# Start-up path of the fused attention and FFN block: finer input loads with their own semaphores, reordered prologue work on the tensor and scalar engines, per-chunk waits on h_t, and filler matmuls between prologue steps

A Trainium2 kernel in raw Bass, reviewed for correctness before it was run.

## The reference

~~~python
import numpy as np
import jax
import jax.numpy as jnp
def _softmax(x, axis=-1):
    return jax.nn.softmax(x, axis=axis)
def _gelu(x):
    return jax.nn.gelu(x, approximate=True)
def _silu(x):
    return jax.nn.silu(x)
def _sigmoid(x):
    return jax.nn.sigmoid(x)
def _layernorm(x, axis=-1, eps=1e-05):
    m = jnp.mean(x, axis=axis, keepdims=True)
    v = jnp.var(x, axis=axis, keepdims=True)
    return (x - m) / jnp.sqrt(v + eps)
def _scatter_add(tgt, idx, src, axis=0):
    return tgt.at[idx].add(src)
def _segment_sum(src, seg, n):
    return jax.ops.segment_sum(src, seg, n)
kernel_name = 'mk_adaln_d1_jaxref_r4_1b4b87'
def setup_inputs(seed: int=0):
    np.random.seed(seed)
    _w = jnp.asarray
    def _L0_attn_setup():
        import jax, jax.numpy as jnp
        import numpy as np
        H = 16
        def _wkv(k, v, time_decay, time_first):
            decay = jnp.exp(-jnp.exp(time_decay.astype(jnp.float32)))
            first = jnp.exp(time_first.astype(jnp.float32))
            w = jnp.exp(jnp.clip(k.astype(jnp.float32), -10.0, 10.0))
            w = w.at[:, 0].multiply(first)
            wt = jnp.swapaxes(w, 0, 1)
            vt = jnp.swapaxes(v.astype(jnp.float32), 0, 1)
            def step(carry, inp):
                num, den = carry
                w_t, v_t = inp
                num = decay * num + w_t * v_t
                den = decay * den + w_t
                return ((num, den), num / (den + 1e-06))
            B, _, _, S = k.shape
            init = (jnp.zeros((B, H, S), jnp.float32), jnp.zeros((B, H, S), jnp.float32))
            _, wkv = jax.lax.scan(step, init, (wt, vt))
            return jnp.swapaxes(wkv, 0, 1).astype(k.dtype)
        key = jax.random.key(seed)
        ks = jax.random.split(key, 5)
        B, T, C = (4, 512, 512)
        S = C // H
        g = 0.5 * (6.0 / (C + C)) ** 0.5 * 3.0 ** 0.5
        x = jax.random.normal(ks[0], (B, T, C), dtype=jnp.float32)
        Wk = jax.random.uniform(ks[1], (C, C), jnp.float32, -g, g)
        Wv = jax.random.uniform(ks[2], (C, C), jnp.float32, -g, g)
        Wr = jax.random.uniform(ks[3], (C, C), jnp.float32, -g, g)
        Wo = jax.random.uniform(ks[4], (C, C), jnp.float32, -g, g)
        time_decay = jnp.full((H, S), -5.0, dtype=jnp.float32)
        time_first = jnp.zeros((H, S), dtype=jnp.float32)
        return {'x': x, 'Wk': Wk, 'Wv': Wv, 'Wr': Wr, 'Wo': Wo, 'time_decay': time_decay, 'time_first': time_first}
    _L0_attn_in = _L0_attn_setup()
    def _L0_ffn_setup():
        import jax, jax.numpy as jnp
        import numpy as np
        GROUP_SIZE = 64
        def ternary_quant(w_fp32, g=GROUP_SIZE):
            w = w_fp32.astype(jnp.bfloat16)
            w_g = w.reshape(-1, g)
            scale = jnp.clip(jnp.mean(jnp.abs(w_g), axis=-1, keepdims=True), 1e-08, None)
            q = jnp.clip(jnp.round(w_g / scale), -1, 1)
            w_hat = (q * scale).reshape(w.shape)
            return w + jax.lax.stop_gradient(w_hat - w)
        def rms_norm(x):
            eps = jnp.finfo(x.dtype).eps.astype(jnp.float32)
            xf = x.astype(jnp.float32)
            inv = jax.lax.rsqrt(jnp.mean(xf * xf, axis=-1, keepdims=True) + eps)
            return (xf * inv).astype(x.dtype)
        key = jax.random.key(seed)
        k1, k2, k3 = jax.random.split(key, 3)
        B, S, D = (2, 512, 512)
        H = 4 * D
        x = jax.random.normal(k1, (B, S, D), dtype=jnp.float32).astype(jnp.bfloat16)
        w_gate_up = jax.random.normal(k2, (2 * H, D), dtype=jnp.float32) * 0.02
        w_proj = jax.random.normal(k3, (D, H), dtype=jnp.float32) * 0.02
        return {'x': x, 'w_gate_up': w_gate_up, 'w_proj': w_proj}
    _L0_ffn_in = _L0_ffn_setup()
    _L0_c = _w((lambda *s: np.random.randn(*s).astype(np.float32) * 0.05)(8, 512))
    _L0_wmod = _w((lambda *s: np.random.randn(*s).astype(np.float32) * 0.05)(512, 6 * 512) * 512 ** (-0.5))
    _d = {'L0_attn_x': _L0_attn_in['x'], 'L0_attn_Wk': _L0_attn_in['Wk'], 'L0_attn_Wv': _L0_attn_in['Wv'], 'L0_attn_Wr': _L0_attn_in['Wr'], 'L0_attn_Wo': _L0_attn_in['Wo'], 'L0_attn_time_decay': _L0_attn_in['time_decay'], 'L0_attn_time_first': _L0_attn_in['time_first'], 'L0_ffn_w_gate_up': _L0_ffn_in['w_gate_up'], 'L0_ffn_w_proj': _L0_ffn_in['w_proj'], 'L0_c': _L0_c, 'L0_wmod': _L0_wmod}
    _x0 = _d['L0_attn_x']
    _d['L0_attn_x'] = jax.random.normal(jax.random.fold_in(jax.random.key(seed), 1), (8, 512, 512), dtype=_x0.dtype)
    del _x0
    return _d
def reference(L0_attn_x, L0_attn_Wk, L0_attn_Wv, L0_attn_Wr, L0_attn_Wo, L0_attn_time_decay, L0_attn_time_first, L0_ffn_w_gate_up, L0_ffn_w_proj, L0_c, L0_wmod):
    def _L0_attn_ref(x, Wk, Wv, Wr, Wo, time_decay, time_first):
        import jax, jax.numpy as jnp
        import numpy as np
        H = 16
        def _wkv(k, v, time_decay, time_first):
            decay = jnp.exp(-jnp.exp(time_decay.astype(jnp.float32)))
            first = jnp.exp(time_first.astype(jnp.float32))
            w = jnp.exp(jnp.clip(k.astype(jnp.float32), -10.0, 10.0))
            w = w.at[:, 0].multiply(first)
            wt = jnp.swapaxes(w, 0, 1)
            vt = jnp.swapaxes(v.astype(jnp.float32), 0, 1)
            def step(carry, inp):
                num, den = carry
                w_t, v_t = inp
                num = decay * num + w_t * v_t
                den = decay * den + w_t
                return ((num, den), num / (den + 1e-06))
            B, _, _, S = k.shape
            init = (jnp.zeros((B, H, S), jnp.float32), jnp.zeros((B, H, S), jnp.float32))
            _, wkv = jax.lax.scan(step, init, (wt, vt))
            return jnp.swapaxes(wkv, 0, 1).astype(k.dtype)
        B, T, C = x.shape
        S = C // H
        k = (x @ Wk.T).reshape(B, T, H, S)
        v = (x @ Wv.T).reshape(B, T, H, S)
        r = (x @ Wr.T).reshape(B, T, H, S)
        wkv = _wkv(k, v, time_decay, time_first)
        rwkv = (jax.nn.sigmoid(r) * wkv).reshape(B, T, C)
        return rwkv @ Wo.T
    def _L0_ffn_ref(x, w_gate_up, w_proj):
        import jax, jax.numpy as jnp
        import numpy as np
        GROUP_SIZE = 64
        def ternary_quant(w_fp32, g=GROUP_SIZE):
            w = w_fp32.astype(jnp.bfloat16)
            w_g = w.reshape(-1, g)
            scale = jnp.clip(jnp.mean(jnp.abs(w_g), axis=-1, keepdims=True), 1e-08, None)
            q = jnp.clip(jnp.round(w_g / scale), -1, 1)
            w_hat = (q * scale).reshape(w.shape)
            return w + jax.lax.stop_gradient(w_hat - w)
        def rms_norm(x):
            eps = jnp.finfo(x.dtype).eps.astype(jnp.float32)
            xf = x.astype(jnp.float32)
            inv = jax.lax.rsqrt(jnp.mean(xf * xf, axis=-1, keepdims=True) + eps)
            return (xf * inv).astype(x.dtype)
        wq_gu = ternary_quant(w_gate_up)
        gu = jnp.einsum('bsd,hd->bsh', x, wq_gu)
        gate, up = jnp.split(gu, 2, axis=-1)
        h = jax.nn.silu(gate) * up
        hn = rms_norm(h)
        wq_p = ternary_quant(w_proj)
        return jnp.einsum('bsh,dh->bsd', hn, wq_p)
    x = L0_attn_x
    mod = (_silu(L0_c) @ L0_wmod).reshape(L0_c.shape[0], 6, 1, -1)
    sa, ca, ga, sb, cb, gb = (mod[:, 0], mod[:, 1], mod[:, 2], mod[:, 3], mod[:, 4], mod[:, 5])
    ga = (2 * (ga >= 0) - 1) * jnp.maximum(jnp.abs(ga), 0.25)
    gb = (2 * (gb >= 0) - 1) * jnp.maximum(jnp.abs(gb), 0.25)
    h = _layernorm(x, axis=-1) * (1 + ca) + sa
    x = x + ga * _L0_attn_ref(h, L0_attn_Wk, L0_attn_Wv, L0_attn_Wr, L0_attn_Wo, L0_attn_time_decay, L0_attn_time_first)
    h = _layernorm(x, axis=-1) * (1 + cb) + sb
    x = x + gb * _L0_ffn_ref(h, L0_ffn_w_gate_up, L0_ffn_w_proj)
    return x
_drawn_inputs = setup_inputs
def setup_inputs(seed=0):
    import zlib
    import numpy as np
    out = dict(_drawn_inputs(seed))
    spreads = {'L0_attn_time_decay': (-5.0, 0.6), 'L0_attn_time_first': (0.0, 0.8)}
    factors = {'L0_attn_Wk': 2.849, 'L0_attn_Wr': 5.723}
    for name, (base, spread) in spreads.items():
        noise = np.random.default_rng([zlib.crc32(name.encode()), seed]).standard_normal(out[name].shape)
        drawn = base * np.exp(spread * noise) if base else spread * noise
        out[name] = jnp.asarray(drawn.astype(out[name].dtype))
    for name, factor in factors.items():
        out[name] = (out[name] * factor).astype(out[name].dtype)
    return out
~~~

## The kernel before

This version passed the check below.

Parts that the change does not touch are left out, as marked.

~~~python
import math
from contextlib import ExitStack
import concourse.bass as bass
from concourse import mybir
F32 = mybir.dt.float32
F32R = mybir.dt.float32r
BF16 = mybir.dt.bfloat16
ALU = mybir.AluOpType
ACT = mybir.ActivationFunctionType
P = 128
B = 8
T = 512
D = 512
HID = 2048
KD = D // P
TT = T // P
GROUP = 64
NJ = HID // P
N_GU = KD * (2 * HID // 512)
N_PIECES = N_GU + NJ
PPB = N_PIECES // B
LN_EPS = 1e-5
DEN_EPS = 1e-6
W_MIN, W_MAX = math.exp(-10.0), math.exp(10.0)
RMS_EPS = 2.0 ** -23
SCALE_MIN = 1.0011717677116394e-08
TERNARY_EDGE = 257.0 / 512.0
SA, CA, GA, SB, CB, GB = range(6)
COL_SA, COL_CA, COL_SB, COL_CB = (4 * n for n in range(4))
def piece_gu(k, h):
    return k * (2 * HID // 512) + h // 512, h % 512
def attn_ffn_block(nc, x, w_attn, pieces, c_t, wmod, decay_in, first_in, out):
    gates_dram = nc.dram_tensor("gates_scratch", (2, B, D), F32, kind="Internal").ap()
    x2_dram = nc.dram_tensor("x2_scratch", (B, T, D), F32, kind="Internal").ap()
    x_v = x.rearrange("b (t p) d -> b p t d", p=P)
    x2_v = x2_dram.rearrange("b (t p) d -> b p t d", p=P)
    out_v = out.rearrange("b (t p) d -> b p t d", p=P)
    w_attn_v = w_attn.rearrange("w (k p) n -> w p k n", p=P)
    wmod_v = wmod.rearrange("(k p) (m n) -> m p k n", p=P, n=D)
    with ExitStack() as ctx:
        def sem(name):
            return ctx.enter_context(nc.semaphore(name))
        def keep(name, shape, dt, stack=ctx):
            return stack.enter_context(nc.sbuf_tensor(name, shape, dt))
        bank = [ctx.enter_context(nc.psum_tensor(f"bank{n}", [P, 512], F32)) for n in range(8)]
        with ExitStack() as early:
# ... lines 47 to 50 left out
            keep("gap1", [P, 4, 512], F32, early)
            wmod_sb = keep("wmod_sb", [P, 6, KD, 512], F32, early)
        wq = keep("wq", [P, N_PIECES, 512], F32R)
        xn = keep("xn", [P, TT, D], F32)
        h_t = keep("h_t", [P, KD, T], F32)
        rw = [keep(f"rw{n}", [P, KD, T], F32) for n in range(2)]
        xres = keep("xres", [P, TT, D], F32)
        mod_cols = keep("mod_cols", [P, 16, B], F32)
        ident = keep("ident", [P, P], F32)
        group_mean = keep("group_mean", [P, P], BF16)
        ones = keep("ones", [P, 4], F32)
        minus_half = keep("minus_half", [P, TT], F32)
        decay = keep("decay", [P, KD], F32)
        first = keep("first", [P, KD], F32)
        c_cols = keep("c_cols", [P, KD, B], F32)
        c_silu = keep("c_silu", [P, KD, B], F32)
        ln_st = keep("ln_st", [P, TT, 6], F32)
        ln_mv = keep("ln_mv", [P, 5, TT], F32)
# ... lines 69 to 73 left out
        phase1 = ExitStack()
        wa = keep("wa", [P, 4, KD, D], F32, phase1)
        kw = keep("kw", [P, 2, T], F32, phase1)
        er = keep("er", [P, 2, T], F32, phase1)
# ... lines 78 to 82 left out
        q_abs = keep("q_abs", [P, 2, 512], BF16, phase1)
        q_sign = keep("q_sign", [P, 2, 512], BF16, phase1)
        q_scale = keep("q_scale", [P, 2, 512], BF16, phase1)
        q_mask = keep("q_mask", [P, 2, 512], BF16, phase1)
        q_mean = keep("q_mean", [P, 512], BF16, phase1)
        q_val = keep("q_val", [P, 2, 512], BF16, phase1)
        yt1 = keep("yt1", [P, D], F32, phase1)
        ga_rows = keep("ga_rows", [P, D], F32, phase1)
        phase1.close()
        phase2 = ExitStack()
        h2 = [keep(f"h2_{n}", [P, 2, KD, T], F32R, phase2) for n in range(2)]
        h2f = keep("h2f", [P, 2, T], F32, phase2)
        sg = keep("sg", [P, 2, T], F32, phase2)
        hid = keep("hid", [P, 2, T], F32, phase2)
        hid_s = keep("hid_s", [P, 2, 2, T], F32R, phase2)
        hid_sq = keep("hid_sq", [P, 2, T], F32, phase2)
        ssq = keep("ssq", [P, 2, T], F32, phase2)
        gb_rows = keep("gb_rows", [P, D], F32, phase2)
        phase2.close()
        x2 = [h_t, rw[0]]
        yt2 = xres
        cols_in = sem("cols_in")
        wmod_in = [sem(f"wmod_in{n}") for n in range(6)]
        wa_in = [sem(f"wa_in{n}") for n in range(4)]
        raw_in = [sem(f"raw_in{n}") for n in range(2)]
        xn_in = sem("xn_in")
        xres_in = sem("xres_in")
        gates_out = sem("gates_out")
        ga_in = sem("ga_in")
        x2_out = sem("x2_out")
        x2_in = sem("x2_in")
        gb_in = sem("gb_in")
        out_out = sem("out_out")
        consts = sem("consts")
        ident_zero = sem("ident_zero")
        mean_zero = sem("mean_zero")
        silu_c = sem("silu_c")
        decay1 = sem("decay1")
        decay_ready = sem("decay_ready")
        mod_filled = sem("mod_filled")
        mod_read = sem("mod_read")
        gate_step = sem("gate_step")
        ln_stats = sem("ln_stats")
        ln_step = sem("ln_step")
        ln_var = sem("ln_var")
        ln_rstd = sem("ln_rstd")
        xn_ready = sem("xn_ready")
        t1_filled = sem("t1_filled")
        ht_ready = sem("ht_ready")
        kvr_filled = sem("kvr_filled")
        exp_ready = sem("exp_ready")
# ... lines 134 to 170 left out
        KVR_BANKS = [(0, 1, 2), (4, 5, 6)]
        WO_BANKS = (2, 0, 1, 2)
        WO_BANKS_END = (7, 4, 5, 6)
        T1_BANKS = (4, 5, 6, 7)
        MEAN_BANK = 3
        def batches(eng, one):
            one(0, 0, True, False)
            with eng.Fori(0, B // 2 - 1) as pair:
                one(pair * 2 + 1, 1, False, False)
                one(pair * 2 + 2, 0, False, False)
            one(B - 1, 1, False, True)
        def at(i):
            return bass.ds(i, 1)
        PER_BATCH = NJ + 3
        def slot_chunk(i, j, is_first, is_last):
            before = 1 if (j >= 2 or is_first) else 0
            if not is_last:
                before += (j > 11) + (j > 13)
            return i * PER_BATCH + (1 + j + before)
        def slot_ssq(i):
            return i * PER_BATCH + 3
        def slot_rows(i, half):
            return i * PER_BATCH + (14 if half == 0 else 17)
        SLOT_SSQ_END = B * PER_BATCH + 1 - 2
        block = ctx.enter_context(nc.Block())
        @block.sync
        def _(sp):
            sp.dma_start(c_cols[:], c_t).then_inc(cols_in, 16)
            sp.dma_start(decay[:], decay_in).then_inc(cols_in, 16)
            sp.dma_start(first[:], first_in).then_inc(cols_in, 16)
            sp.dma_start(wmod_sb[:, SA], wmod_v[SA]).then_inc(wmod_in[SA], 16)
            sp.dma_start(xn[:], x_v[0]).then_inc(xn_in, 16)
            sp.dma_start(wmod_sb[:, CA], wmod_v[CA]).then_inc(wmod_in[CA], 16)
            for w in range(3):
                sp.dma_start(wa[:, w], w_attn_v[w]).then_inc(wa_in[w], 16)
            for q in range(2):
                sp.dma_start(raw[:, q], pieces[q]).then_inc(raw_in[q], 16)
            for m in (SB, CB, GA, GB):
                sp.dma_start(wmod_sb[:, m], wmod_v[m]).then_inc(wmod_in[m], 16)
            sp.dma_start(wa[:, 3], w_attn_v[3]).then_inc(wa_in[3], 16)
            sp.dma_start(xres[:], x_v[0]).then_inc(xres_in, 16)
            def rows_of(rows, i):
                return rows[i] if isinstance(i, int) else rows[at(i)].rearrange("a p t d -> p (a t) d")
            def tile_of(rows, i, t):
                return rows[i, :, t] if isinstance(i, int) else rows[at(i), :, t].rearrange("a p d -> p (a d)")
            def gate_of(g, i):
                row = gates_dram[g, i:i + 1, :] if isinstance(i, int) else gates_dram[g, at(i), :]
                return row.broadcast_to([P, D])
            def load_pieces(i, is_last):
                for n in range(PPB):
                    if is_last and n + 2 >= PPB:
                        break
                    sp.wait_ge(sign_ready, i * PPB + n + 1)
                    if isinstance(i, int):
                        src = pieces[i * PPB + n + 2]
                    else:
# ... lines 227 to 232 left out
            def attention(i, parity, is_first, is_last):
                if not is_last:
                    sp.wait_ge(t1_filled, (i + 1) * KD)
                    sp.dma_start(xn[:], rows_of(x_v, i + 1)).then_inc(xn_in, 16)
                load_pieces(i, is_last)
                if is_first:
# ... lines 239 to 248 left out
                sp.wait_ge(x2_out, i * TT * 16)
                sp.dma_start(xres[:], rows_of(x_v, i)).then_inc(xres_in, 16)
                sp.wait_ge(y_read, (i + 1) * TT)
                sp.dma_start(ga_rows[:], gate_of(0, i)).then_inc(ga_in, 16)
            batches(sp, attention)
            store_x2(B - 1)
            sp.wait_ge(x2_out, B * TT * 16)
            sp.wait_ge(wq_ready, N_PIECES)
            sp.dma_start(gb_rows[:], gate_of(1, 0)).then_inc(gb_in, 16)
            def store_out(i, parity):
                for t in range(TT):
                    sp.wait_ge(out_ready, i * TT + t + 1)
                    sp.dma_start(tile_of(out_v, i, t), x2[parity][:, t]).then_inc(out_out, 16)
            def ffn(i, parity, is_first, is_last):
                if not is_first:
                    sp.wait_ge(out_read, i * TT)
                    sp.dma_start(gb_rows[:], gate_of(1, i)).then_inc(gb_in, 16)
                    store_out(i - 1, 1 - parity)
                    if not is_last:
                        sp.wait_ge(out_out, i * TT * 16)
                if not is_last:
                    sp.dma_start(x2[1 - parity][:], rows_of(x2_v, i + 1)).then_inc(x2_in, 16)
            batches(sp, ffn)
            store_out(B - 1, 1)
            sp.wait_ge(out_out, B * TT * 16)
        @block.tensor
        def _(pe):
            def modulation(m, into, filled):
                pe.wait_ge(wmod_in[m], 16)
                for k in range(KD):
                    mm = nc.tensor.matmul(bank[into][0:B, :], c_silu[:, k, :], wmod_sb[:, m, k, :],
                                          start=(k == 0), stop=(k == KD - 1))
                mm.then_inc(filled, 1)
            def mod_columns(row, into):
                for c in range(2 * KD):
                    mm = nc.tensor.transpose(bank[into][:, c * B:(c + 1) * B],
                                             mod_rows[0:B, row + c // KD, (c % KD) * P:(c % KD + 1) * P],
                                             ident[0:B, 0:B])
                mm.then_inc(mod_filled, 1)
            def transpose_rows(k, into):
                for t in range(TT):
                    mm = nc.tensor.transpose(bank[into][:, t * P:(t + 1) * P], xn[:, t, k * P:(k + 1) * P], ident[:])
                return mm
            def rows_1(b):
                for k in range(KD):
                    transpose_rows(k, T1_BANKS[k]).then_inc(t1_filled, 1)
            def mean_of_groups(i, n):
                pe.wait_ge(abs_ready, i * PPB + n + 1)
                if not (isinstance(i, int) and i == 0 and n == 0):
                    pe.wait_ge(mean_read, i * PPB + n)
                nc.tensor.matmul(bank[MEAN_BANK][:], group_mean[:], q_abs[:, n % 2, :],
                                 start=True, stop=True).then_inc(mean_filled, 1)
            def project_out(i, parity, t, banks=WO_BANKS):
                for k in range(KD):
                    mm = nc.tensor.matmul(bank[banks[t]][:], rw[parity][:, k, t * P:(t + 1) * P], wa[:, 3, k, :],
                                          start=(k == 0), stop=(k == KD - 1))
                mm.then_inc(y_filled, 1)
            def attention(i, parity, is_first, is_last):
                pe.wait_ge(ht_ready, (i + 1) * KD)
                for c in range(KD):
                    if c >= 2:
                        pe.wait_ge(kv_read, i * KD + c - 1)
                        pe.wait_ge(er_ready, i * KD + c - 1)
                    for w in range(3):
                        if is_first and c == 0 and w == 0:
                            pe.wait_ge(mod_read, 3)
                        if is_first and c == 0:
                            pe.wait_ge(wa_in[w], 16)
                        if c == 0 and not is_first:
                            pe.wait_ge(y_read, (i - 1) * TT + w + 2)
                        for k in range(KD):
                            mm = nc.tensor.matmul(bank[KVR_BANKS[c % 2][w]][:], wa[:, w, k, c * P:(c + 1) * P],
                                                  h_t[:, k, :], start=(k == 0), stop=(k == KD - 1))
                        mm.then_inc(kvr_filled, 1)
                        tile = 3 * c + w
                        if tile % 2 == 1:
                            mean_of_groups(i, tile // 2)
                pe.wait_ge(kv_read, i * KD + 3)
                pe.wait_ge(er_ready, i * KD + 3)
                if is_first:
                    modulation(SB, WO_BANKS[0], y_filled)
                    modulation(CB, WO_BANKS[1], y_filled)
                    modulation(GA, WO_BANKS[2], y_filled)
                    pe.wait_ge(y_read, 2)
                    pe.wait_ge(mean_read, PPB)
                    mod_columns(2, MEAN_BANK)
                    pe.wait_ge(kv_read, (i + 1) * KD)
                    pe.wait_ge(er_ready, (i + 1) * KD)
                    pe.wait_ge(xn_ready, (i + 2) * TT)
                    rows_1(i + 1)
                    pe.wait_ge(y_read, 1)
                    modulation(GB, WO_BANKS[3], y_filled)
                    pe.wait_ge(mod_read, 4)
                    return
                pe.wait_ge(rw_ready, i * KD)
                if is_last:
                    project_out(i - 1, 1 - parity, 0, WO_BANKS_END)
                    pe.wait_ge(kv_read, (i + 1) * KD)
                    pe.wait_ge(er_ready, (i + 1) * KD)
                    for t in range(1, TT):
                        project_out(i - 1, 1 - parity, t, WO_BANKS_END)
                    return
                project_out(i - 1, 1 - parity, 0)
                project_out(i - 1, 1 - parity, 1)
                pe.wait_ge(kv_read, (i + 1) * KD)
                pe.wait_ge(er_ready, (i + 1) * KD)
                pe.wait_ge(xn_ready, (i + 2) * TT)
                rows_1(i + 1)
                project_out(i - 1, 1 - parity, 2)
                pe.wait_ge(y_read, i * TT + 1)
                project_out(i - 1, 1 - parity, 3)
            pe.wait_ge(silu_c, 1)
            pe.wait_ge(consts, 5)
            modulation(SA, 0, mod_filled)
            modulation(CA, 1, mod_filled)
            pe.wait_ge(xn_ready, TT)
            rows_1(0)
            pe.wait_ge(mod_read, 2)
            mod_columns(0, 2)
            batches(pe, attention)
            def wait_pair(s):
                pe.wait_ge(pair_read, s - 1)
            def rows_2(s, parity, half):
                transpose_rows(2 * half, 2 * parity)
                transpose_rows(2 * half + 1, 2 * parity + 1).then_inc(pair_filled, 1)
            def up(s, sp_, parity, j):
                wait_pair(s)
                for g in range(2):
                    for k in range(KD):
                        q, col = piece_gu(k, g * HID + j * P)
                        for part in range(2):
                            mm = nc.tensor.matmul(bank[2 * sp_ + g][:], wq[:, q, col:col + P], h2[parity][:, part, k, :],
                                                  start=(k == 0 and part == 0), stop=(k == KD - 1 and part == 1))
                mm.then_inc(pair_filled, 1)
            def down_tile(j, buf, t):
                for part in range(2):
                    mm = nc.tensor.matmul(bank[4 + t][:], hid_s[:, buf, part, t * P:(t + 1) * P], wq[:, N_GU + j, :],
                                          start=(j == 0 and part == 0), stop=(j == NJ - 1 and part == 1))
                return mm
            def down(i, j):
                pe.wait_ge(lo_ready, i * NJ + j + 1)
                for t in range(TT):
# ... lines 391 to 395 left out
            def sum_squares(i, s, sp_, parity):
                wait_pair(s)
                pe.wait_ge(ssq_ready, (i + 1) * (NJ - 1))
                for t in range(TT):
                    mm = nc.tensor.matmul(bank[2 * sp_][:, t:t + 1], ssq[:, parity, t * P:(t + 1) * P], ones[:, 0:1],
                                          start=True, stop=True)
                mm.then_inc(pair_filled, 1)
            pe.wait_ge(rw_ready, B * KD)
# ... lines 404 to 434 left out
                        rows_2(slot_rows(i, half), (parity + (14, 17)[half]) % 2, half)
            batches(pe, ffn)
            for t in range(TT):
                if t == TT - 1:
                    sum_squares(B - 1, SLOT_SSQ_END, SLOT_SSQ_END % 2, 1)
                for j in (NJ - 2, NJ - 1):
                    if t == 0:
                        pe.wait_ge(lo_ready, (B - 1) * NJ + j + 1)
                    mm = down_tile(j, j % 2, t)
                mm.then_inc(out_filled, 1)
        def mod_col(col, b):
            return mod_cols[:, col, b:b + 1] if isinstance(b, int) else mod_cols[:, col, at(b)]
        def wait_hid_used(eng, i, j, is_first):
            if j >= 2:
                eng.wait_ge(h_used, i * (NJ - 1) + j - 1)
            elif not is_first:
                if j == 0:
                    eng.wait_ge(h_used, i * (NJ - 1))
                else:
                    eng.wait_ge(out_filled, i * TT)
        @block.scalar
        def _(act):
            act.wait_ge(cols_in, 48)
            nc.scalar.activation(c_silu[:], c_cols[:], ACT.Silu).then_inc(silu_c, 1)
            nc.scalar.activation(decay[:], decay[:], ACT.Exp).then_inc(decay1, 1)
            nc.scalar.activation(first[:], first[:], ACT.Exp).then_inc(decay_ready, 1)
            act.wait_ge(decay1, 1)
            nc.scalar.activation(decay[:], decay[:], ACT.Exp, scale=-1.0).then_inc(decay_ready, 1)
            def modulate(b, k):
                act.wait_ge(t1_filled, b * KD + k + 1)
                nc.scalar.activation(h_t[:, k, :], bank[T1_BANKS[k]][:], ACT.Identity,
                                     scale=mod_col(COL_CA + k, b), bias=mod_col(COL_SA + k, b)
                                     ).then_inc(ht_ready, 1)
            def abs_and_sign(i, n):
                act.wait_ge(raw_in[n % 2], (i * (PPB // 2) + n // 2 + 1) * 16)
                if not (isinstance(i, int) and i == 0 and n < 2):
                    act.wait_ge(wq_ready, i * PPB + n - 1)
                nc.scalar.activation(q_abs[:, n % 2, :], raw[:, n % 2, :], ACT.Abs).then_inc(abs_ready, 1)
                nc.scalar.activation(q_sign[:, n % 2, :], raw[:, n % 2, :], ACT.Sign).then_inc(sign_ready, 1)
            act.wait_ge(mod_read, 3)
            for k in range(KD):
                modulate(0, k)
            abs_and_sign(0, 0)
            def attention(i, parity, is_first, is_last):
                for c in range(KD):
                    for w in range(3):
                        if w == 0:
                            act.wait_ge(kvr_filled, i * 12 + 3 * c + 1)
                            if not (is_first and c < 2):
                                act.wait_ge(kv_read, i * KD + c - 1)
                            nc.scalar.activation(kw[:, c % 2, :], bank[KVR_BANKS[c % 2][0]][:],
                                                 ACT.Exp).then_inc(exp_ready, 1)
                        if w == 2:
                            act.wait_ge(kvr_filled, i * 12 + 3 * c + 3)
                            if not (is_first and c < 2):
                                act.wait_ge(prod_done, i * KD + c - 1)
                            nc.scalar.activation(er[:, c % 2, :], bank[KVR_BANKS[c % 2][2]][:], ACT.Exp,
                                                 scale=-1.0).then_inc(er_ready, 1)
                        tile = 3 * c + w
                        if tile % 2 == 1:
                            n = tile // 2
                            act.wait_ge(mean_filled, i * PPB + n + 1)
                            if not (is_first and n == 0):
                                act.wait_ge(scale_ready, i * PPB + n)
                            nc.scalar.activation(q_mean[:], bank[MEAN_BANK][:], ACT.Copy).then_inc(mean_read, 1)
                            if n + 1 < PPB:
                                abs_and_sign(i, n + 1)
                            elif not is_last:
                                abs_and_sign(i + 1, 0)
                if not is_last:
                    for k in range(KD):
                        modulate(i + 1, k)
            batches(act, attention)
            def rows_hi(b, half, parity):
                for k in (2 * half, 2 * half + 1):
                    act.wait_ge(h2f_ready, b * KD + k + 1)
                    nc.scalar.activation(h2[parity][:, 0, k, :], h2f[:, k % 2, :], ACT.Copy).then_inc(hi2_ready, 1)
            rows_hi(0, 0, 0)
            rows_hi(0, 1, 0)
            act.wait_ge(wq_ready, N_PIECES)
            def ffn(i, parity, is_first, is_last):
                for j in range(NJ):
                    s = slot_chunk(i, j, is_first, is_last)
                    sp_ = (parity + slot_chunk(0, j, is_first, is_last)) % 2
                    act.wait_ge(pair_filled, s + 1)
                    nc.scalar.activation(sg[:, j % 2, :], bank[2 * sp_][:], ACT.Silu).then_inc(silu_ready, 1)
                    act.wait_ge(pair_read, s + 1)
                    wait_hid_used(act, i, j, is_first)
                    nc.scalar.activation(hid_s[:, j % 2, 0, :], hid[:, j % 2, :], ACT.Copy).then_inc(hi_ready, 1)
                    if j == 0:
                        nc.scalar.activation(ssq[:, parity, :], hid[:, 0, :], ACT.Square).then_inc(sq_ready, 1)
                    else:
                        if j == 1 and not is_first:
                            act.wait_ge(ssq_ready, i * (NJ - 1))
                        if j >= 3:
                            act.wait_ge(ssq_ready, i * (NJ - 1) + j - 2)
                        nc.scalar.activation(hid_sq[:, j % 2, :], hid[:, j % 2, :], ACT.Square).then_inc(sq_ready, 1)
                    if not is_last and j in (11, 13):
                        rows_hi(i + 1, (j - 11) // 2, 1 - parity)
            batches(act, ffn)
        @block.vector
        def _(dve):
            nc.vector.memset(minus_half[:], -0.5).then_inc(consts, 1)
            nc.vector.memset(ones[:], 1.0).then_inc(consts, 1)
            nc.vector.memset(group_mean[:], 0.0).then_inc(mean_zero, 1)
            dve.wait_ge(mean_zero, 1)
            nc.vector.memset(group_mean[0:GROUP, 0:GROUP], 1.0 / GROUP).then_inc(consts, 1)
            nc.vector.memset(group_mean[GROUP:P, GROUP:P], 1.0 / GROUP).then_inc(consts, 1)
            def take_part(row, into, filled, count, read):
                dve.wait_ge(filled, count)
                nc.vector.tensor_scalar(mod_rows[0:B, row, :], bank[into][0:B, :], float(row % 2), None,
                                        ALU.add).then_inc(read, 1)
            def take_columns(col, into, count):
                dve.wait_ge(mod_filled, count)
                nc.vector.tensor_copy(mod_cols[:, col:col + 2 * KD, :].rearrange("p c b -> p (c b)"),
                                      bank[into][:, 0:2 * KD * B]).then_inc(mod_read, 1)
            def stats(b, rows):
                for t in range(TT):
                    nc.vector.bn_stats(ln_st[:, t, :], rows[:, t, :]).then_inc(ln_stats, 1)
                mean_e, m2_e, mean_o, m2_o = (ln_st[:, :, n] for n in (1, 2, 4, 5))
                dve.wait_ge(ln_stats, (b + 1) * TT)
                nc.vector.tensor_tensor(ln_mv[:, 0, :], mean_e, mean_o, ALU.add).then_inc(ln_step, 1)
                nc.vector.tensor_tensor(ln_mv[:, 1, :], mean_e, mean_o, ALU.subtract).then_inc(ln_step, 1)
                nc.vector.tensor_tensor(ln_mv[:, 2, :], m2_e, m2_o, ALU.add).then_inc(ln_step, 1)
                dve.wait_ge(ln_step, b * 6 + 3)
                nc.vector.tensor_scalar(ln_mean[:], ln_mv[:, 0, :], 0.5, None, ALU.mult).then_inc(ln_step, 1)
                nc.vector.scalar_tensor_tensor(out=ln_mv[:, 3, :], in0=ln_mv[:, 1, :], scalar=0.25,
                                               in1=ln_mv[:, 1, :], op0=ALU.mult, op1=ALU.mult).then_inc(ln_step, 1)
                nc.vector.tensor_scalar(ln_mv[:, 4, :], ln_mv[:, 2, :], 1.0 / D, LN_EPS,
                                        ALU.mult, ALU.add).then_inc(ln_step, 1)
                dve.wait_ge(ln_step, b * 6 + 6)
                nc.vector.tensor_tensor(ln_ve[:], ln_mv[:, 3, :], ln_mv[:, 4, :], ALU.add).then_inc(ln_var, 1)
            def normalize(b, rows):
                dve.wait_ge(ln_rstd, b + 1)
                for t in range(TT):
                    nc.vector.tensor_scalar(xn[:, t, :], rows[:, t, :], ln_mean[:, t:t + 1], rstd[:, t:t + 1],
                                            ALU.subtract, ALU.mult).then_inc(xn_ready, 1)
            dve.wait_ge(xn_in, 16)
            stats(0, xn)
            take_part(0, 0, mod_filled, 1, mod_read)
            normalize(0, xn)
            take_part(1, 1, mod_filled, 2, mod_read)
            take_columns(COL_SA, 2, 3)
            dve.wait_ge(decay_ready, 2)
            def clip(i, c):
                dve.wait_ge(exp_ready, i * KD + c + 1)
                nc.vector.tensor_scalar(kw[:, c % 2, :], kw[:, c % 2, :], W_MIN, W_MAX,
                                        ALU.max, ALU.min).then_inc(clip_done, 1)
            def recur(i, c):
                n = i * KD + c + 1
                dve.wait_ge(clip_done, n)
                nc.vector.tensor_tensor(kw[:, c % 2, 0:1], kw[:, c % 2, 0:1], first[:, c:c + 1],
                                        ALU.mult).then_inc(first_done, 1)
                dve.wait_ge(first_done, n)
                nc.vector.tensor_tensor_scan(den[:], decay[:, c:c + 1].to_broadcast([P, T]), kw[:, c % 2, :], 0.0,
                                             ALU.mult, ALU.add).then_inc(den_done, 1)
                dve.wait_ge(kvr_filled, i * 12 + 3 * c + 2)
                nc.vector.tensor_tensor(wv[:], bank[KVR_BANKS[c % 2][1]][:], kw[:, c % 2, :],
                                        ALU.mult).then_inc(kv_read, 1)
                dve.wait_ge(den_done, n)
                nc.vector.tensor_scalar(den[:], den[:], DEN_EPS, None, ALU.add).then_inc(den_eps, 1)
                dve.wait_ge(kv_read, n)
                nc.vector.tensor_tensor_scan(num[:], decay[:, c:c + 1].to_broadcast([P, T]), wv[:], 0.0,
                                             ALU.mult, ALU.add).then_inc(num_done, 1)
            def finish(i, c, parity):
# ... lines 600 to 621 left out
                dve.wait_ge(rest_ready, q + 1)
                nc.vector.tensor_tensor(value, a, value, ALU.add).then_inc(value_ready, 1)
            def take_y(i, banks=WO_BANKS):
                dve.wait_ge(ga_in, (i + 1) * 16)
                for t in range(TT):
                    dve.wait_ge(y_filled, (i + 1) * TT + t + 1)
                    if t > 0 or isinstance(i, int) and i > 0:
                        dve.wait_ge(x2_ready, i * TT + t)
                    nc.vector.tensor_tensor(yt1[:], bank[banks[t]][:], ga_rows[:], ALU.mult).then_inc(y_read, 1)
            def attention(i, parity, is_first, is_last):
                for c in range(KD):
                    for w in range(3):
                        if w == 0:
                            if c > 0:
                                finish(i, c - 1, parity)
                            clip(i, c)
                        if w == 1:
                            recur(i, c)
                        tile = 3 * c + w
                        if tile % 2 == 1:
                            quantize_abs(i, tile // 2, is_first)
                        if w == 1 and c == 1 and not is_last:
                            dve.wait_ge(xn_in, (i + 2) * 16)
                            stats(i + 1, xn)
                        if w == 1 and c == 2 and not is_last:
                            normalize(i + 1, xn)
                finish(i, KD - 1, parity)
                if is_first:
                    take_part(2, WO_BANKS[0], y_filled, 1, y_read)
                    take_part(3, WO_BANKS[1], y_filled, 2, y_read)
                    for g in range(2):
                        dve.wait_ge(y_filled, g + 3)
                        nc.vector.tensor_copy(gates[0:B, g, :], bank[WO_BANKS[g + 2]][0:B, :]).then_inc(y_read, 1)
                        if g == 0:
                            take_columns(COL_SB, MEAN_BANK, 4)
                    gate, sign = gates[0:B], gate_signs[0:B]
                    dve.wait_ge(y_read, 4)
                    nc.vector.tensor_scalar(sign, gate, 0.0, 2.0, ALU.is_ge, ALU.mult).then_inc(gate_step, 1)
                    dve.wait_ge(gate_step, 1)
                    nc.vector.tensor_scalar(sign, sign, -1.0, None, ALU.add).then_inc(gate_step, 1)
                    dve.wait_ge(gate_step, 2)
                    nc.vector.tensor_tensor(gate, gate, sign, ALU.mult).then_inc(gate_step, 1)
                    dve.wait_ge(gate_step, 3)
                    nc.vector.scalar_tensor_tensor(out=gate, in0=gate, scalar=0.25, in1=sign,
                                                   op0=ALU.max, op1=ALU.mult).then_inc(gate_step, 1)
# ... lines 667 to 673 left out
            def rows_lo(b, half, s, sp_, parity):
                dve.wait_ge(pair_filled, s + 1)
                if not (isinstance(s, int) and s == 0):
                    dve.wait_ge(pair_read, s)
                for n in range(2):
                    k = 2 * half + n
                    nc.vector.tensor_scalar(h2f[:, n, :], bank[2 * sp_ + n][:], mod_col(COL_CB + k, b),
                                            mod_col(COL_SB + k, b), ALU.mult, ALU.add).then_inc(h2f_ready, 1)
                for n in range(2):
# ... lines 683 to 690 left out
            def take_out(i, tiles=range(TT)):
                dve.wait_ge(gb_in, (i + 1) * 16)
                for t in tiles:
                    dve.wait_ge(out_filled, i * TT + t + 1)
                    nc.vector.tensor_tensor(yt2[:, t, :], bank[4 + t][:], gb_rows[:], ALU.mult).then_inc(out_read, 1)
            def mean_square(s, sp_):
                dve.wait_ge(pair_filled, s + 1)
                nc.vector.tensor_scalar(ms[:], bank[2 * sp_][:, 0:TT], 1.0 / HID, RMS_EPS,
                                        ALU.mult, ALU.add).then_inc(pair_read, 1)
            def add_residual(i, parity, tiles=range(TT)):
# ... lines 701 to 706 left out
            def ffn(i, parity, is_first, is_last):
                for j in range(NJ):
# ... lines 709 to 712 left out
                    if not (is_first and j < 2):
                        dve.wait_ge(sq_ready, g - 1)
                    nc.vector.tensor_tensor(hid[:, j % 2, :], bank[2 * sp_ + 1][:], sg[:, j % 2, :],
                                            ALU.mult).then_inc(pair_read, 1)
                    dve.wait_ge(hi_ready, g + 1)
# ... lines 718 to 741 left out
        def _(pool):
# ... lines 743 to 751 left out
            def quantize(i, n):
# ... lines 753 to 758 left out
                pool.wait_ge(sign_ready, q + 1)
                dst = wq[:, q, :] if isinstance(q, int) else wq[:, at(q), :].rearrange("p a n -> p (a n)")
                nc.gpsimd.tensor_tensor(dst, value, q_sign[:, n % 2, :], ALU.mult).then_inc(wq_ready, 1)
            def add_x(i):
# ... lines 763 to 793 left out
def kernel(L0_attn_x, L0_attn_Wk, L0_attn_Wv, L0_attn_Wr, L0_attn_Wo, L0_attn_time_decay, L0_attn_time_first,
# ... lines 795 to 801 left out
    arrays = {
        "x": np.asarray(L0_attn_x),
        "w_attn": w_attn,
        "pieces": np.concatenate([gate_up.reshape(N_GU, P, 512), proj]),
        "c_t": np.asarray(L0_c).T.reshape(KD, P, B).transpose(1, 0, 2),
        "wmod": np.asarray(L0_wmod),
        "decay_in": np.asarray(L0_attn_time_decay).reshape(KD, P).T,
# ... lines 809 to 812 left out
    args = [nc.dram_tensor(n, a.shape, mybir.dt.from_np(a.dtype), kind="ExternalInput").ap() for n, a in arrays.items()]
    out = nc.dram_tensor("out", (B, T, D), F32, kind="ExternalOutput").ap()
# ... lines 815 to 818 left out
~~~

## The change

The change shortens the time before the first attention matmuls. The first x tiles and the SA and CA modulation weights arrive as separate DMAs with one semaphore each, so statistics and matmuls can start on the first piece. Work not needed at once, such as the decay and first exponentials and the CA modulation, moves later. The k projection waits for each h_t chunk instead of all four, and `hold_clock` issues throwaway matmuls so that the tensor engine does not fall back to its slow clock while it waits.

~~~diff
--- before.py
+++ after.py
@@ -17,8 +17,9 @@
 GROUP = 64
 NJ = HID // P
 N_GU = KD * (2 * HID // 512)
 N_PIECES = N_GU + NJ
+HOLD_A, HOLD_B = 12, 16
 PPB = N_PIECES // B
 LN_EPS = 1e-5
 DEN_EPS = 1e-6
 W_MIN, W_MAX = math.exp(-10.0), math.exp(10.0)
@@ -101,9 +102,12 @@
         phase2.close()
         x2 = [h_t, rw[0]]
         yt2 = xres
         cols_in = sem("cols_in")
-        wmod_in = [sem(f"wmod_in{n}") for n in range(6)]
+        c_in = sem("c_in")
+        x0_in = [sem(f"x0_in{t}") for t in range(TT)]
+        wmod_chunk_in = [[sem(f"wmod_in{m}_{k}") for k in range(KD)] for m in (SA, CA)]
+        wmod_in = {m: sem(f"wmod_in{m}") for m in (SB, CB, GA, GB)}
         wa_in = [sem(f"wa_in{n}") for n in range(4)]
         raw_in = [sem(f"raw_in{n}") for n in range(2)]
         xn_in = sem("xn_in")
         xres_in = sem("xres_in")
@@ -194,15 +198,18 @@
         SLOT_SSQ_END = B * PER_BATCH + 1 - 2
         block = ctx.enter_context(nc.Block())
         @block.sync
         def _(sp):
-            sp.dma_start(c_cols[:], c_t).then_inc(cols_in, 16)
+            sp.dma_start(c_cols[:], c_t).then_inc(c_in, 16)
+            for t in range(TT):
+                sp.dma_start(xn[:, t], x_v[0, :, t]).then_inc(x0_in[t], 16)
+            for m in (SA, CA):
+                for k in range(KD):
+                    sp.dma_start(wmod_sb[:, m, k], wmod_v[m, :, k]).then_inc(wmod_chunk_in[m][k], 16)
+            sp.dma_start(wa[:, 0], w_attn_v[0]).then_inc(wa_in[0], 16)
             sp.dma_start(decay[:], decay_in).then_inc(cols_in, 16)
             sp.dma_start(first[:], first_in).then_inc(cols_in, 16)
-            sp.dma_start(wmod_sb[:, SA], wmod_v[SA]).then_inc(wmod_in[SA], 16)
-            sp.dma_start(xn[:], x_v[0]).then_inc(xn_in, 16)
-            sp.dma_start(wmod_sb[:, CA], wmod_v[CA]).then_inc(wmod_in[CA], 16)
-            for w in range(3):
+            for w in range(1, 3):
                 sp.dma_start(wa[:, w], w_attn_v[w]).then_inc(wa_in[w], 16)
             for q in range(2):
                 sp.dma_start(raw[:, q], pieces[q]).then_inc(raw_in[q], 16)
             for m in (SB, CB, GA, GB):
@@ -273,10 +280,13 @@
             sp.wait_ge(out_out, B * TT * 16)
         @block.tensor
         def _(pe):
             def modulation(m, into, filled):
-                pe.wait_ge(wmod_in[m], 16)
+                if m not in (SA, CA):
+                    pe.wait_ge(wmod_in[m], 16)
                 for k in range(KD):
+                    if m in (SA, CA):
+                        pe.wait_ge(wmod_chunk_in[m][k], 16)
                     mm = nc.tensor.matmul(bank[into][0:B, :], c_silu[:, k, :], wmod_sb[:, m, k, :],
                                           start=(k == 0), stop=(k == KD - 1))
                 mm.then_inc(filled, 1)
             def mod_columns(row, into):
@@ -303,9 +313,8 @@
                     mm = nc.tensor.matmul(bank[banks[t]][:], rw[parity][:, k, t * P:(t + 1) * P], wa[:, 3, k, :],
                                           start=(k == 0), stop=(k == KD - 1))
                 mm.then_inc(y_filled, 1)
             def attention(i, parity, is_first, is_last):
-                pe.wait_ge(ht_ready, (i + 1) * KD)
                 for c in range(KD):
                     if c >= 2:
                         pe.wait_ge(kv_read, i * KD + c - 1)
                         pe.wait_ge(er_ready, i * KD + c - 1)
@@ -316,8 +325,10 @@
                             pe.wait_ge(wa_in[w], 16)
                         if c == 0 and not is_first:
                             pe.wait_ge(y_read, (i - 1) * TT + w + 2)
                         for k in range(KD):
+                            if c == 0 and w == 0:
+                                pe.wait_ge(ht_ready, i * KD + k + 1)
                             mm = nc.tensor.matmul(bank[KVR_BANKS[c % 2][w]][:], wa[:, w, k, c * P:(c + 1) * P],
                                                   h_t[:, k, :], start=(k == 0), stop=(k == KD - 1))
                         mm.then_inc(kvr_filled, 1)
                         tile = 3 * c + w
@@ -359,13 +370,18 @@
                 project_out(i - 1, 1 - parity, 3)
             pe.wait_ge(silu_c, 1)
             pe.wait_ge(consts, 5)
             modulation(SA, 0, mod_filled)
-            modulation(CA, 1, mod_filled)
             pe.wait_ge(xn_ready, TT)
             rows_1(0)
+            modulation(CA, 1, mod_filled)
+            def hold_clock(count):
+                for _ in range(count):
+                    nc.tensor.matmul(bank[MEAN_BANK][:, 0:P], group_mean[:], group_mean[:], start=True, stop=True)
+            hold_clock(HOLD_A)
             pe.wait_ge(mod_read, 2)
             mod_columns(0, 2)
+            hold_clock(HOLD_B)
             batches(pe, attention)
             def wait_pair(s):
                 pe.wait_ge(pair_read, s - 1)
             def rows_2(s, parity, half):
@@ -453,14 +469,8 @@
                 else:
                     eng.wait_ge(out_filled, i * TT)
         @block.scalar
         def _(act):
-            act.wait_ge(cols_in, 48)
-            nc.scalar.activation(c_silu[:], c_cols[:], ACT.Silu).then_inc(silu_c, 1)
-            nc.scalar.activation(decay[:], decay[:], ACT.Exp).then_inc(decay1, 1)
-            nc.scalar.activation(first[:], first[:], ACT.Exp).then_inc(decay_ready, 1)
-            act.wait_ge(decay1, 1)
-            nc.scalar.activation(decay[:], decay[:], ACT.Exp, scale=-1.0).then_inc(decay_ready, 1)
             def modulate(b, k):
                 act.wait_ge(t1_filled, b * KD + k + 1)
                 nc.scalar.activation(h_t[:, k, :], bank[T1_BANKS[k]][:], ACT.Identity,
                                      scale=mod_col(COL_CA + k, b), bias=mod_col(COL_SA + k, b)
@@ -470,11 +480,18 @@
                 if not (isinstance(i, int) and i == 0 and n < 2):
                     act.wait_ge(wq_ready, i * PPB + n - 1)
                 nc.scalar.activation(q_abs[:, n % 2, :], raw[:, n % 2, :], ACT.Abs).then_inc(abs_ready, 1)
                 nc.scalar.activation(q_sign[:, n % 2, :], raw[:, n % 2, :], ACT.Sign).then_inc(sign_ready, 1)
+            act.wait_ge(c_in, 16)
+            nc.scalar.activation(c_silu[:], c_cols[:], ACT.Silu).then_inc(silu_c, 1)
             act.wait_ge(mod_read, 3)
             for k in range(KD):
                 modulate(0, k)
+            act.wait_ge(cols_in, 32)
+            nc.scalar.activation(decay[:], decay[:], ACT.Exp).then_inc(decay1, 1)
+            nc.scalar.activation(first[:], first[:], ACT.Exp).then_inc(decay_ready, 1)
+            act.wait_ge(decay1, 1)
+            nc.scalar.activation(decay[:], decay[:], ACT.Exp, scale=-1.0).then_inc(decay_ready, 1)
             abs_and_sign(0, 0)
             def attention(i, parity, is_first, is_last):
                 for c in range(KD):
                     for w in range(3):
@@ -549,8 +566,10 @@
                 nc.vector.tensor_copy(mod_cols[:, col:col + 2 * KD, :].rearrange("p c b -> p (c b)"),
                                       bank[into][:, 0:2 * KD * B]).then_inc(mod_read, 1)
             def stats(b, rows):
                 for t in range(TT):
+                    if isinstance(b, int) and b == 0:
+                        dve.wait_ge(x0_in[t], 16)
                     nc.vector.bn_stats(ln_st[:, t, :], rows[:, t, :]).then_inc(ln_stats, 1)
                 mean_e, m2_e, mean_o, m2_o = (ln_st[:, :, n] for n in (1, 2, 4, 5))
                 dve.wait_ge(ln_stats, (b + 1) * TT)
                 nc.vector.tensor_tensor(ln_mv[:, 0, :], mean_e, mean_o, ALU.add).then_inc(ln_step, 1)
@@ -568,9 +587,8 @@
                 dve.wait_ge(ln_rstd, b + 1)
                 for t in range(TT):
                     nc.vector.tensor_scalar(xn[:, t, :], rows[:, t, :], ln_mean[:, t:t + 1], rstd[:, t:t + 1],
                                             ALU.subtract, ALU.mult).then_inc(xn_ready, 1)
-            dve.wait_ge(xn_in, 16)
             stats(0, xn)
             take_part(0, 0, mod_filled, 1, mod_read)
             normalize(0, xn)
             take_part(1, 1, mod_filled, 2, mod_read)
@@ -640,9 +658,9 @@
                         tile = 3 * c + w
                         if tile % 2 == 1:
                             quantize_abs(i, tile // 2, is_first)
                         if w == 1 and c == 1 and not is_last:
-                            dve.wait_ge(xn_in, (i + 2) * 16)
+                            dve.wait_ge(xn_in, (i + 1) * 16)
                             stats(i + 1, xn)
                         if w == 1 and c == 2 and not is_last:
                             normalize(i + 1, xn)
                 finish(i, KD - 1, parity)
~~~

## The check

The check is the build for the chip, then a run in the instruction-level simulator with its race detector on. The run must end, and the outputs must be finite and agree with the reference within bounds. The ways it can end:

A. it passes
B. a data race: two accesses to the same memory (SBUF, PSUM or DRAM) that nothing orders, a PSUM bank conflict among them
C. a semaphore race: a wait that different increments can meet, or an increment or clear that is not ordered with a wait and can change what the wait sees
D. deadlock or hang: instructions wait on each other for ever, whether the build finds the cycle, the simulator stops, or the run times out
E. NaN or inf turns up in an output or on the way
F. wrong values: finite, but they differ from the reference by more than the check allows
G. a read of memory that was never written or still holds another tile's data, or an access out of bounds
H. the build refuses the kernel: no space, an operand or instruction that the hardware rules do not allow, or a check of the builder such as low-precision accumulation
I. the chip stops the program with an error

## The review, before the run

Several parts of the file are not shown, so claims about them rest on the visible lines.

**h_t and the weakened wait (most doubtful).** The old `pe.wait_ge(ht_ready, (i + 1) * KD)` covered more than h_t. It also proved that ACT had finished reading `T1_BANKS` 4 to 7. The new `pe.wait_ge(ht_ready, i * KD + k + 1)` applies only at c=0, w=0.
- By k=3 it reaches `i*4 + 4`, the old value. Only the k=0..2 matmuls into bank 0 can run earlier than before.
- Banks 4, 5 and 6 are first rewritten at c=1, after that point.
- Bank 0 is guarded by `mod_read >= 3` in batch 0 and by `y_read >= (i-1)*TT + 2` afterwards. For i=1 that value is 2, the CB read of bank 0. For i>=2 it is tile t=1 of `project_out(i-2)`, also bank 0.
- The earlier c=2 use of bank 0 is closed by `kv_read` and `er_ready` before the projections.
- `modulate(i+1, k)` waits for `rows_1(i+1)`, which PE issues after every h_t read of batch i.

**hold_clock and bank 3.** It reads `group_mean` after `pe.wait_ge(consts, 5)`; the last DVE memsets of that tensor feed this count, and they follow `mean_zero`.
- It writes `bank[MEAN_BANK][:, 0:P]`. No other engine touches bank 3 in the prologue: SA and CA use banks 0 and 1, the columns bank 2, the transposes 4 to 7.
- ACT first reads bank 3 after `mean_filled >= 1`, an increment on a later PE matmul that overwrites the whole bank with `start=True`.
- The Trainium skill page on TensorE says matmuls start and complete in program order, so the fillers are done by then. Accumulation groups here already rely on this, with only the last matmul incrementing.
- The operands are bf16 [128,128], and the output is fp32 of 128 columns in one bank.

**Prologue cycle check.** PE fills SA (`mod_filled` 1), then waits `xn_ready` 4. DVE runs `stats`, `take_part(0)`, which needs only 1, then `normalize`, giving 4. PE runs `rows_1(0)` and CA (2); `take_part(1)` gives `mod_read` 2; `mod_columns` gives `mod_filled` 3; `take_columns` gives `mod_read` 3. ACT then modulates. No step needs a later one.

**Decay and first.** ACT waits `cols_in` 32, and exactly two DMAs now feed it. `decay_ready` reaches 2 after the second decay exponential, and DVE waits for that before its attention loop. ACT by then needs only DMAs, `mod_read` 3 and `t1_filled`, all available. `decay1` still orders the in-place pair.

**xn and xn_in.** Batch 0 no longer increments `xn_in`. The load in attention(i) brings it to `(i+1)*16`, matching the new wait for i=0..6. Only one such load is in flight, because the next needs `t1_filled`, hence `normalize`, hence the previous wait. The four `x0_in` semaphores are each waited on before `bn_stats` for that tile. The next xn load follows them through `xn_ready` and `t1_filled`.

**wmod_sb.** The SA and CA chunks have eight separate semaphores, indexed 0 and 1 by SA and CA. The dictionary serves the other four modulations. `wmod_sb[:, m, k]` and `wmod_v[m, :, k]` are both [128,512]. `wmod_sb` comes from the early stack that is released before `wq`, so their addresses can overlap. CA is now read later, but still before batch 0 on the in-order PE. A later Pool write is gated through ACT's and DVE's quantize work by `mean_of_groups` on PE.

**Other points.**
- c_cols has its own `c_in`, waited before the Silu.
- About eleven semaphores are added net.
- The extra register waits have the form `i * KD + n`, already used on PE.
- The arithmetic reaching the output is unchanged, and every input is written before its read.

The remaining risk is the detector's treatment of back-to-back PE writes to bank 3, or a hidden use of `cols_in` or `xn_in`.

Chances: A 91%, B 3%, C 1%, D 2%, E 0.5%, F 1%, G 0.5%, H 0.8%, I 0.2%.

Forecast: A

## The result

The version passed the check.

## Which parts matter

Each of these was run through the same check:

- the change without its part at lines 363 to 462 (from `modulation(CA, 1, mod_filled)`) of the kernel before: deadlocked ("DeadlockException: Deadlock detected! / simulate(): machine quiescent with 19 timeline(s) still parked — deadlock: /   core 0 I-3047: parked on SemWait { wait: SyncWait { sync_type: semaphore, id: 100, ant_name: Some("cols_in"), wait_mode: sem_ge_imm, wait_value: Some(48), wait_reg: None }, receive_overhead_ns: 8 }")
- the change without its part at lines 474 to 477 (from `act.wait_ge(mod_read, 3)`) of the kernel before: deadlocked ("DeadlockException: Deadlock detected! / simulate(): machine quiescent with 12 timeline(s) still parked — deadlock: /   core 0 I-3075: parked on SemWait { wait: SyncWait { sync_type: semaphore, id: 139, ant_name: Some("mod_read"), wait_mode: sem_ge_imm, wait_value: Some(3), wait_reg: None }, receive_overhead_ns: 4 }")

## Why

The two runs with a part left out settle one point: the scalar-engine prologue and the `c_cols` load had to move together.

**`cols_in`.** SP now loads `c_cols` with `.then_inc(c_in, 16)`. Only the `decay` and `first` loads raise `cols_in`, to 32, which is what `act.wait_ge(cols_in, 32)` asks. The run that kept the old lines from `modulation(CA, 1, mod_filled)` on also kept the old head of the ACT program, `act.wait_ge(cols_in, 48)`. SP issues both loads without a wait before them, the sum stops at 32, and the tool reported a wait on `cols_in` with `wait_value: Some(48)`. This is a count that nothing can reach, not a ring of engines.

**The Silu.** `act.wait_ge(c_in, 16)` and the Silu must stand before `act.wait_ge(mod_read, 3)`. Without the new lines around that wait, no Silu of `c_cols` is issued.
- PE's first wait is `pe.wait_ge(silu_c, 1)`, ahead of `modulation(SA, 0, mod_filled)`.
- DVE's `take_part(0, 0, mod_filled, 1, mod_read)` needs that matmul, so `mod_read` stays 0.
- ACT's first wait is then `mod_read` at 3, as the tool reported.

A Silu placed after that wait would close a true ring of ACT, PE and DVE (not run).

**`xn_in`.** Batch 0 now arrives on four `x0_in` semaphores, so `xn_in` reaches 16 only with the load of x[1]. `dve.wait_ge(xn_in, (i + 1) * 16)` matches. With the old `(i + 2) * 16`, DVE in batch 0 would need 32. The load that brings 32 waits for `t1_filled` 8, hence for `rows_1(1)` and for `xn_ready` 8, which DVE gives in `normalize(1)`, later in its own program than the wait. That would deadlock (not run).

**Split loads.** Each x tile and each SA or CA chunk has its own semaphore, waited to 16. The Trainium skill page "DMA: Bandwidth & Descriptors" says that DMAs in flight on one shared semaphore can satisfy a stepped wait with each other's partial increments. One shared semaphore with steps of 16 would have had that fault (not run).

**`h_t`.** `pe.wait_ge(ht_ready, i * KD + k + 1)` reaches 4(i+1) at k=3. The early matmuls, k=0 to 2, write only bank 0, guarded by `mod_read` 3 in batch 0 and by `y_read` afterwards. Banks 4, 5 and 6 are written from c=1, after the full count, so ACT's reads of the transposes are over. A wait of `i * KD` would have let PE read unfinished chunks (not run).

**Fillers.** `hold_clock` reads `group_mean` after `pe.wait_ge(consts, 5)` and writes bank 3, which no other engine shown touches that early. ACT reads the bank only after `mean_filled`, raised by a later PE matmul with `start=True`. Bank 1 at the first call or bank 2 at the second would have put the fillers over CA results or columns that DVE may still have to read (not run).

**Not settled.** The first of the two runs also dropped the fillers and the new PE order, but it stopped on `cols_in`, so it says nothing about either. No run isolates the `ht_ready`, `xn_in` or split-load parts. The fifth `consts` increment and part of the chain that keeps Pool's `wq` writes behind PE's reads of `wmod_sb` lie in lines left out; for those the pass itself is the evidence.

## On a chip

The pass covers ordering and values, not the purpose of the fillers: whether 12 and 16 matmuls of 128 columns keep the PE clock up is open, since the Trainium skill page "TensorE: Matmul & The Clock Gate" describes a free-running activity window that makes the effect vary from run to run. Nothing shown gives a time, before or after the change.

## The review in hindsight

The forecast was right. The deciding step was the count in "ACT waits `cols_in` 32, and exactly two DMAs now feed it", together with the prologue trace from SA to ACT's first `modulate`. The runs with a part left out broke exactly there: on `cols_in` at 48, and on `mod_read` at 3 when the Silu was missing.

The runs do not test the review's order of risk. It put `h_t` first, which no run isolates, and gave the decay block and the prologue trace a short paragraph each, and those are the places where a half-applied edit stopped the kernel. The trace also starts with "PE fills SA" and leaves out the step before it: `c_in`, the Silu and `silu_c`. The `c_in` wait appears only under "Other points", without saying that the Silu must precede `act.wait_ge(mod_read, 3)`.

The residual risk it named, a hidden use of `cols_in` or `xn_in`, and the detector's view of PE writes in bank 3, did not materialise.

## What to carry to other kernels

When a load moves to a semaphore of its own, recount the old semaphore on both sides: every wait that counted the moved load must drop by what that load used to add, or it may wait for a sum that cannot arrive or arrives too late, and a consumer of the moved data must still be ordered behind the load, for example by a wait on the new semaphore. When prologue work is reordered, trace the whole chain from the first load to the first consumer and check that no engine waits for a result whose own trigger is missing or comes later in its program. When a transfer is cut into pieces consumed one by one, give each piece in flight its own semaphore, or wait only for the full sum of all the DMAs in flight on the shared one.
